# A change to a kernel

A Trainium2 kernel in raw Bass for eight cores. Each change is traced through the code before it is run; then its result is given, and at the end why.

## The inputs

From the reference program:

~~~python
kernel_name = 'mk_seq_preln_d1_jaxref_1024_e22fb6'
def setup_inputs(seed: int = 0):
    np.random.seed(seed)
    _w = jnp.asarray
    def _L0_attn_setup():
        import jax, jax.numpy as jnp
        import numpy as np
        import math
        D_MODEL, HEADS, KQ = (1024, 16, 64)
        B, S = (4, 2048)
        key = jax.random.key(seed)
        k0, k1, k2, k3, k4 = jax.random.split(key, 5)
        scale = D_MODEL ** (-0.5)
        return {'x_BSE': jax.random.normal(k0, (B, S, D_MODEL), dtype=jnp.float32), 'w_q': jax.random.normal(k1, (D_MODEL, HEADS, KQ), dtype=jnp.float32) * scale, 'w_k': jax.random.normal(k2, (D_MODEL, HEADS, KQ), dtype=jnp.float32) * scale, 'w_v': jax.random.normal(k3, (D_MODEL, HEADS, KQ), dtype=jnp.float32) * scale, 'w_o': jax.random.normal(k4, (D_MODEL, HEADS, KQ), dtype=jnp.float32) * scale}
    _L0_attn_in = _L0_attn_setup()
    def _L0_ffn_setup():
        import jax, jax.numpy as jnp
        import numpy as np
        N_HEADS = 4
        RAILS = 64
        RAIL_W = 16
        MULT = 4
        N_EMBD = RAILS * RAIL_W
        B, T = (4, 2048)
        key = jax.random.key(seed)
        k1, k2, k3, k4 = jax.random.split(key, 4)
        x = jax.random.normal(k1, (B, T, N_EMBD), dtype=jnp.float32)
        rail_maker = jax.random.normal(k2, (N_HEADS, RAILS, RAIL_W, RAIL_W), dtype=jnp.float32) * 0.02
        rail_up_proj = jax.random.normal(k3, (N_HEADS, RAILS, RAIL_W * MULT, RAIL_W), dtype=jnp.float32) * 0.02
        w_cproj = jax.random.normal(k4, (N_EMBD, N_EMBD * MULT * N_HEADS), dtype=jnp.float32) * 0.02
        return {'x': x, 'rail_maker': rail_maker, 'rail_up_proj': rail_up_proj, 'w_cproj': w_cproj}
    _L0_ffn_in = _L0_ffn_setup()
    _d = {
        "L0_attn_x_BSE": _L0_attn_in["x_BSE"],
        "L0_attn_w_q": _L0_attn_in["w_q"],
        "L0_attn_w_k": _L0_attn_in["w_k"],
        "L0_attn_w_v": _L0_attn_in["w_v"],
        "L0_attn_w_o": _L0_attn_in["w_o"],
        "L0_ffn_rail_maker": _L0_ffn_in["rail_maker"],
        "L0_ffn_rail_up_proj": _L0_ffn_in["rail_up_proj"],
        "L0_ffn_w_cproj": _L0_ffn_in["w_cproj"],
    }
    _x0 = _d["L0_attn_x_BSE"]
    _d["L0_attn_x_BSE"] = jax.random.normal(jax.random.fold_in(jax.random.key(seed), 1), (16, 2048, 1024), dtype=_x0.dtype)
    del _x0
    return _d
~~~

## The kernel

This version passes the check below.

~~~python
import numpy as np
import ml_dtypes
import concourse.bass as bass
import concourse.mybir as mybir
from concourse.bass_utils import run_bass_kernel_spmd
F32 = mybir.dt.float32
BF16 = mybir.dt.bfloat16
AF = mybir.ActivationFunctionType
ALU = mybir.AluOpType
AX = mybir.AxisListType
S = 2048
E = 1024
NCH = 8
NPAIR = 8
MSHIFT = 60.0
STEPS = [(b, kt) for b in range(4) for kt in range(4 * b + 4)]
NST = len(STEPS)
NIT = NPAIR * NST
DIAG = [i for i, (b, kt) in enumerate(STEPS) if kt >= 4 * b]
BLOCK_END = {i: b for i, (b, kt) in enumerate(STEPS) if kt == 4 * b + 3}
NU = 64
SB = 16512
O_X = 0
O_R = (65536, 98304)
O_SL = (131072, 147456)
O_P = 163840
O_DN = 172032
O_W = 180224
O_STG = 188416
O_XC = 196608
O_MEAN = 204800
O_RS = 206848
O_CONST = 208896
UNIT_MM = {"K": 8, "Q": 8, "V": 32, "NK": 1, "NQ": 1, "BC": 2, "RL": 16, "M": 8, "E": 8, "O": 8}
UNIT_COST = {"K": 4, "Q": 4, "V": 1.3, "NK": 4, "NQ": 4, "BC": 1, "RL": 1, "M": 4, "E": 4, "O": 4}
def pair_units(s, p):
    names = ["K0", "Q0", "K1", "Q1", "NK0", "NQ0", "V0", "K2", "Q2", "NK1", "NQ1", "V1",
             "K3", "Q3", "NK2", "NQ2", "V2", "NK3", "NQ3", "V3"]
    return [(nm[:-1], s, p, int(nm[-1])) for nm in names] + [("BC", s, p, 0)]
def plan(s):
    if s == 0:
        before = []
        names = ["M0", "E0", "M1", "E1", "K0", "Q0", "V0", "M2", "E2", "K1", "Q1", "NK0", "NQ0", "V1",
                 "M3", "E3", "K2", "Q2", "NK1", "NQ1", "V2", "K3", "Q3", "NK2", "NQ2", "NK3", "NQ3", "V3"]
        for nm in names:
            before.append((nm[:-1], s, 0, int(nm[-1])))
        before.append(("BC", s, 0, 0))
    else:
        before = pair_units(s, 0)
    by_step = []
    for p in range(NPAIR - 1):
        us = pair_units(s, p + 1)
        if s == 0 and p == 0:
            us = us + [("RL", 0, 0, i) for i in range(8)]
        items = [(u, j) for u in us for j in range(UNIT_MM[u[0]])]
        total = sum(UNIT_COST[u[0]] for u, j in items)
        width = [512 - 128 * max(0, kt - 4 * b) for b, kt in STEPS]
        chunks = [[] for _ in STEPS]
        done, t, upto = 0.0, 0, width[0] / sum(width)
        for u, j in items:
            while done / total >= upto and t < NST - 1:
                t += 1
                upto += width[t] / sum(width)
            chunks[t].append((u, j))
            done += UNIT_COST[u[0]]
        by_step += chunks
    own = [[] for _ in STEPS]
    for i in range(64):
        own[12 + i * 12 // 64].append((("O", s, 0, i // 8), i % 8))
        own[24 + i * 8 // 64].append((("O", s, 1, i // 8), i % 8))
    for i in range(32):
        own[32 + i * 8 // 32].append((("O", s, 2, i // 8), i % 8))
    own[35] += [(("M", s, 1, 0), j) for j in range(8)]
    own[38] += [(("E", s, 1, 0), j) for j in range(8)]
    by_step += own
    behind = [("O", s, 2, ec) for ec in range(4, 8)] + [("O", s, 3, ec) for ec in range(4)]
    behind += [("M", s, 1, 1)] + [("O", s, 3, ec) for ec in range(4, 8)] + [("E", s, 1, 1)]
    return before, by_step, behind
PLAN = [plan(0), plan(1)]
UID = {}
for _s in range(2):
    _b, _st, _h = PLAN[_s]
    for _u in _b:
        UID[_u] = len(UID)
    for _c in _st:
        for _u, _j in _c:
            if _j == 0:
                UID[_u] = len(UID)
    for _u in _h:
        UID[_u] = len(UID)
NF = len(UID)
def ln_index(s, second, sp):
    return 4 * (2 * s + second) + sp
FF_NORMS = [
    {0: (0, 1, 2), 1: (0, 1, 3), 6: (1, 0, 0), 12: (1, 0, 1), 18: (1, 0, 2), 24: (1, 0, 3)},
    {0: (1, 1, 2), 1: (1, 1, 3)},
]
LN_ORDER = [(s, second, sp) for s in range(2) for second in range(2) for sp in range(4)]
LI = {}
for _s in range(2):
    for _k in sorted(FF_NORMS[_s]):
        LI[FF_NORMS[_s][_k]] = len(LI)
def build_program():
    nc = bass.Bass("TRN2", target_bir_lowering=False)
    xt = nc.dram_tensor("xt", [2, E, S], F32, kind="ExternalInput").ap()
    wqkv = nc.dram_tensor("wqkv", [NPAIR, 3, 128, 1024], F32, kind="ExternalInput").ap()
    wo = nc.dram_tensor("wo", [128, 8192], F32, kind="ExternalInput").ap()
    wcp = nc.dram_tensor("wcp", [16, 128, 8192], F32, kind="ExternalInput").ap()
    mkT = nc.dram_tensor("mkT", [128, 1024], F32, kind="ExternalInput").ap()
    upT = nc.dram_tensor("upT", [128, 4096], F32, kind="ExternalInput").ap()
    y = nc.dram_tensor("y", [2, E, S], F32, kind="ExternalOutput").ap()
    wcpb = nc.dram_tensor("wcpb", [16, 128, 8192], BF16, kind="Internal").ap()
    wob = nc.dram_tensor("wob", [128, 8192], BF16, kind="Internal").ap()
    railsd = nc.dram_tensor("railsd", [128, 4096], BF16, kind="Internal").ap()
    mask_np = np.zeros((128, 2, 128), dtype=ml_dtypes.bfloat16)
    for k in range(128):
        mask_np[k, :, k:] = 1.0
    onesm_np = np.full((128, 128), 1.0 / 1024.0, dtype=ml_dtypes.bfloat16)
    ind_np = np.zeros((128, 2), dtype=ml_dtypes.bfloat16)
    ind_np[0:64, 0] = 1.0
    ind_np[64:128, 1] = 1.0
    sel_np = np.zeros((2, 256), dtype=np.float32)
    sel_np[0, 0:128] = 1.0
    sel_np[1, 128:256] = 1.0
    h_mask = nc.inline_tensor(mask_np.reshape(128, 256), name="c_mask")
    h_onesm = nc.inline_tensor(onesm_np, name="c_onesm")
    h_ind = nc.inline_tensor(ind_np, name="c_ind")
    h_sel = nc.inline_tensor(sel_np, name="c_sel")
    def sb(name, shape, dt, off):
        return nc.alloc_sbuf_tensor_at(name, shape, dt, offset=SB + off)
    xbuf = sb("xbuf", [128, 16384], F32, O_X)
    lnt = [sb("ln1_0", [128, 16384], BF16, O_R[0]), sb("ln1_1", [128, 16384], BF16, O_R[1])]
    avt = [sb("avt_0", [128, 16384], BF16, O_R[1]), sb("avt_1", [128, 16384], BF16, O_R[0])]
    ln2 = [sb("ln2_0", [128, 16384], BF16, O_R[0]), sb("ln2_1", [128, 16384], BF16, O_R[1])]
    mkb = sb("mkb", [128, 1024], BF16, O_R[1] + 12288)
    upb = sb("upb", [128, 4096], BF16, O_R[1] + 14336)
    railt = sb("railt", [128, 4096], BF16, O_R[1] + 22528)
    qs = [sb("qs%d" % i, [128, 2048], BF16, O_SL[i]) for i in range(2)]
    ks = [sb("ks%d" % i, [128, 2048], BF16, O_SL[i] + 4096) for i in range(2)]
    vs = [sb("vs%d" % i, [128, 4096], BF16, O_SL[i] + 8192) for i in range(2)]
    wot = [sb("wot%d" % i, [128, 8192], BF16, O_SL[i]) for i in range(2)]
    wff = [sb("wff%d" % i, [128, 8192], BF16, O_SL[i]) for i in range(2)]
    pt = [sb("pt%d" % i, [128, 1024], BF16, O_P + 2048 * i) for i in range(4)]
    dt_ = [sb("dt%d" % i, [128, 512], F32, O_DN + 4096 * i) for i in range(2)]
    nt = [sb("nt%d" % i, [128, 512], F32, O_DN + 4096 * i + 2048) for i in range(2)]
    hT = [sb("hT0", [128, 4096], BF16, O_P), sb("hT1", [128, 4096], BF16, O_DN)]
    wk = sb("wk", [128, 1024], BF16, O_W)
    wq = sb("wq", [128, 1024], BF16, O_W + 2048)
    wv = sb("wv", [128, 1024], BF16, O_W + 4096)
    sq = [sb("sq%d" % i, [128, 512], BF16, O_W + 6144 + 1024 * i) for i in range(2)]
    rails = sb("rails", [128, 4096], BF16, O_W)
    stg = [sb("stg%d" % i, [128, 512], F32, O_STG + 2048 * i) for i in range(4)]
    xc = sb("xc", [128, 4096], BF16, O_XC)
    mean = sb("mean", [128, 512], F32, O_MEAN)
    rs = sb("rs", [128, 512], F32, O_RS)
    mask2 = sb("mask2", [128, 256], BF16, O_CONST)
    onesm = sb("onesm", [128, 128], BF16, O_CONST + 512)
    ind = sb("ind", [128, 2], BF16, O_CONST + 768)
    crow = sb("crow", [128, 4], F32, O_CONST + 800)
    bias = [sb("bias%d" % i, [128, 8], F32, O_CONST + 832 + 32 * i) for i in range(2)]
    nmx = sb("nmx", [2, 8], F32, O_CONST + 896)
    kmx = sb("kmx", [2, 1], F32, O_CONST + 928)
    pr = sb("pr", [2, 4], F32, O_CONST + 960)
    lpr = sb("lpr", [2, 4], F32, O_CONST + 992)
    bd = sb("bd", [2, 4], F32, O_CONST + 1024)
    sel = sb("sel", [2, 256], F32, O_CONST + 1056)
    psS = nc.alloc_psum_tensor("psS", [128, 2048], F32)
    psA = nc.alloc_psum_tensor("psA", [128, 1024], F32)
    psF = nc.alloc_psum_tensor("psF", [128, 1024], F32)
    def fbank(uid):
        return psF[:, 512 * (uid % 2):512 * (uid % 2) + 512]
    def cbank(n):
        b = n % 3
        return psF[:, 0:512] if b == 2 else psA[:, 512 * b:512 * b + 512]
    lbank = psF[:, 512:1024]
    from contextlib import ExitStack
    stack = ExitStack()
    def sem(name):
        return stack.enter_context(nc.semaphore(name))
    consts_in = sem("consts_in")
    crow_set = sem("crow_set")
    ones_set = sem("ones_set")
    mkup_in = sem("mkup_in")
    rail_st = sem("rail_st")
    rail_ld = sem("rail_ld")
    wob_st = sem("wob_st")
    wo_in = sem("wo_in")
    wcp_st = [sem("wcp_st%d" % i) for i in range(4)]
    w_in = {"K": sem("wk_in"), "Q": sem("wq_in"), "V": sem("wv_in")}
    wff_in = [sem("wff_in0"), sem("wff_in1")]
    x_in = [sem("x_in%d" % i) for i in range(4)]
    st_in = [sem("st_in%d" % i) for i in range(4)]
    y_out = [sem("y_out%d" % i) for i in range(4)]
    f_mm = sem("f_mm")
    f_out = [sem("f_out0"), sem("f_out1")]
    sq_ev = sem("sq_ev")
    km_ev = sem("km_ev")
    pr_ev = sem("pr_ev")
    lpr_ev = sem("lpr_ev")
    bd_ev = sem("bd_ev")
    sc_mm = sem("sc_mm")
    p_exp = sem("p_exp")
    p_mask = sem("p_mask")
    av_blk = sem("av_blk")
    d_cp = sem("d_cp")
    n_cp = sem("n_cp")
    d_rc = sem("d_rc")
    avt_ev = sem("avt_ev")
    ln_cast = sem("ln_cast")
    ln_sq = sem("ln_sq")
    l_mm = sem("l_mm")
    l_mean = sem("l_mean")
    l_var = sem("l_var")
    ln_log = sem("ln_log")
    ln_rs = sem("ln_rs")
    ln_sub = sem("ln_sub")
    ln_done = sem("ln_done")
    r_mm = sem("r_mm")
    gelu = sem("gelu")
    c_mm = sem("c_mm")
    c_add = sem("c_add")
    def slot(s, p):
        return (s + p) % 2
    def wff_of(s, g):
        return wff[(slot(s, 7) + g) % 2]
    def ends(chunk):
        return [u for u, j in chunk if j == UNIT_MM[u[0]] - 1]
    def ln_src(key, c):
        s, second, sp = key
        if s == 1 and not second:
            return stg[c % 4][:]
        return xbuf[:, c * 2048 + sp * 512:c * 2048 + sp * 512 + 512]
    def ln_dst(key, c):
        s, second, sp = key
        t = ln2[s] if second else lnt[s]
        return t[:, c * 2048 + sp * 512:c * 2048 + sp * 512 + 512]
    def diag_index(T):
        return (T // NST) * len(DIAG) + DIAG.index(T % NST)
    def width(it):
        b, kt = STEPS[it % NST]
        return 512 - 128 * max(0, kt - 4 * b)
    def block_index(s, it):
        if 0 <= it < NIT and it % NST in BLOCK_END:
            return (s * NPAIR + it // NST) * 4 + BLOCK_END[it % NST]
        return None
    def wait_unit_out(eng, u):
        eng.wait_ge(f_out[UID[u] % 2], UID[u] // 2 + 1)
    def wait_unit_mm(eng, u):
        eng.wait_ge(f_mm, UID[u] + 1)
    def wait_mean_mm(eng, key):
        if ("M",) + key in UID:
            wait_unit_mm(eng, ("M",) + key)
        else:
            eng.wait_ge(l_mm, 2 * LI[key] + 1)
    def wait_square_mm(eng, key):
        if ("E",) + key in UID:
            wait_unit_mm(eng, ("E",) + key)
        else:
            eng.wait_ge(l_mm, 2 * LI[key] + 2)
    def wait_var(eng, key):
        if ("E",) + key in UID:
            wait_unit_out(eng, ("E",) + key)
        else:
            eng.wait_ge(l_var, LI[key] + 1)
    def tensor(pe):
        def unit(u, j):
            kind, s, p, i = u
            uid = UID[u]
            ps = fbank(uid)
            n = s * NPAIR + p
            end = j == UNIT_MM[kind] - 1
            if j == 0:
                if uid >= 2:
                    pe.wait_ge(f_out[uid % 2], uid // 2)
                if kind in ("K", "Q", "V"):
                    if i == 0:
                        pe.wait_ge(w_in[kind], 16 * (n + 1))
                    if p == 0 and kind == "K":
                        pe.wait_ge(ln_done, 8 * ln_index(s, 0, i) + 8)
            if kind in ("K", "Q"):
                w = wk if kind == "K" else wq
                mm = pe.matmul(ps, w[:, 128 * j:128 * j + 128],
                               lnt[s][:, j * 2048 + i * 512:j * 2048 + i * 512 + 512],
                               start=(j == 0), stop=end)
            elif kind == "V":
                tt, c = divmod(j, 8)
                tok = c * 2048 + i * 512 + tt * 128
                mm = pe.matmul(ps[:, 128 * tt:128 * tt + 128], lnt[s][:, tok:tok + 128],
                               wv[:, 128 * c:128 * c + 128], start=(c == 0), stop=(c == 7))
            elif kind in ("NK", "NQ"):
                nn = n * 8 + 2 * i + (kind == "NQ")
                pe.wait_ge(sq_ev, nn + 1)
                mm = pe.matmul(ps[0:2, :], ind[:], sq[nn % 2][:], start=True, stop=True)
            elif kind == "BC":
                if j == 0:
                    pe.wait_ge(bd_ev, n + 1)
                mm = pe.matmul(ps[:, 4 * j:4 * j + 4], sel[:, 128 * j:128 * j + 128], bd[:, 0:4],
                               start=True, stop=True)
            elif kind == "RL":
                if i == 0 and j == 0:
                    pe.wait_ge(mkup_in, 32)
                g, t = divmod(j, 4)
                G = 4 * i + g
                mm = pe.matmul(ps[32 * t:32 * t + 32, 128 * g:128 * g + 128],
                               mkb[32 * t:32 * t + 32, 32 * G:32 * G + 32],
                               upb[32 * t:32 * t + 32, 128 * G:128 * G + 128],
                               start=True, stop=True, tile_position=(32 * t, 32 * t))
            elif kind == "O":
                if i == 0 and j == 0:
                    pe.wait_ge(wo_in, 16 * (s + 1))
                    pe.wait_ge(avt_ev, (s * NPAIR + 7) * 4 + p + 1)
                mm = pe.matmul(ps, wot[1 - slot(s, 7)][:, 1024 * j + 128 * i:1024 * j + 128 * i + 128],
                               avt[s][:, j * 2048 + p * 512:j * 2048 + p * 512 + 512],
                               start=(j == 0), stop=end)
            else:
                k = ln_index(s, p, i)
                if kind == "M":
                    pe.wait_ge(ln_cast, 8 * k + j + 1)
                else:
                    pe.wait_ge(ln_sq, 8 * k + j + 1)
                mm = pe.matmul(ps, onesm[:], xc[:, 512 * j:512 * j + 512], start=(j == 0), stop=end)
            if end:
                mm.then_inc(f_mm, 1)
        def scores(s, it):
            p, t = divmod(it, NST)
            b, kt = STEPS[t]
            T = s * NIT + it
            w = width(it)
            sl = slot(s, p)
            if t == 0:
                wait_unit_out(pe, ("K", s, p, 3))
                wait_unit_out(pe, ("Q", s, p, 3))
            if it >= 2:
                pe.wait_ge(p_exp, T - 1)
            elif it == 0 and s == 1:
                pe.wait_ge(gelu, 2 * NU)
            for hh in range(2):
                mm = pe.matmul(
                    psS[:, (T % 2) * 1024 + 512 * hh + 512 - w:(T % 2) * 1024 + 512 * hh + 512],
                    ks[sl][64 * hh:64 * hh + 64, 128 * kt:128 * kt + 128],
                    qs[sl][64 * hh:64 * hh + 64, 512 * b + 512 - w:512 * b + 512],
                    start=True, stop=True)
            mm.then_inc(sc_mm, 1)
        def values(s, it):
            p, t = divmod(it, NST)
            b, kt = STEPS[t]
            T = s * NIT + it
            w = width(it)
            bi = (s * NPAIR + p) * 4 + b
            sl = slot(s, p)
            if t == 0:
                wait_unit_out(pe, ("V", s, p, 3))
                wait_unit_out(pe, ("V", s, p, 2))
                if it == 0:
                    pe.wait_ge(ones_set, 2 * (s + 1))
            if kt == 0 and bi > 0:
                pe.wait_ge(d_cp, bi)
                pe.wait_ge(n_cp, bi)
            if kt >= 4 * b:
                pe.wait_ge(p_mask, diag_index(T) + 1)
            elif it >= NIT - 2:
                pe.wait_ge(p_exp, T + 1)
            for hh in range(2):
                mm = pe.matmul(
                    psA[:, 512 * hh + 512 - w:512 * hh + 512],
                    vs[sl][:, 256 * kt + 128 * hh:256 * kt + 128 * hh + 128],
                    pt[T % 4][:, 512 * hh + 512 - w:512 * hh + 512],
                    start=(kt == 0), stop=(kt == 4 * b + 3))
            if kt == 4 * b + 3:
                mm.then_inc(av_blk, 1)
        def rail(s, u, h):
            g, tt = divmod(u, 4)
            G = 2 * g + h
            c = G % 8
            qn = (s * NU + u) * 2 + h
            if qn > s * 2 * NU:
                pe.wait_ge(gelu, qn)
            else:
                pe.wait_ge(p_exp, (s + 1) * NIT)
                pe.wait_ge(rail_ld, 16 * (s + 1))
            if g < 4:
                pe.wait_ge(ln_done, 8 * ln_index(s, 1, tt) + c + 1)
            for t in range(4):
                mm = pe.matmul(psS[:, 512 * t:512 * t + 512],
                               rails[32 * t:32 * t + 32, 128 * G:128 * G + 128],
                               ln2[s][32 * t:32 * t + 32, c * 2048 + tt * 512:c * 2048 + tt * 512 + 512],
                               start=True, stop=True, tile_position=(32 * t, 0))
            mm.then_inc(r_mm, 1)
        def norm_sum(key, square):
            k = ln_index(*key)
            if square:
                pe.wait_ge(l_mean, LI[key] + 1)
            elif LI[key] > 0:
                pe.wait_ge(l_var, LI[key])
            for c in range(NCH):
                pe.wait_ge(ln_sq if square else ln_cast, 8 * k + c + 1)
                mm = pe.matmul(lbank, onesm[:], xc[:, 512 * c:512 * c + 512],
                               start=(c == 0), stop=(c == 7))
            mm.then_inc(l_mm, 1)
        pe.wait_ge(consts_in, 64)
        for s in range(2):
            before, by_step, behind = PLAN[s]
            if s == 1:
                pe.wait_ge(c_add, NU * NCH)
                pe.wait_ge(l_var, 6)
            for u in before:
                for j in range(UNIT_MM[u[0]]):
                    unit(u, j)
            for it in range(NIT + 2):
                if it < NIT:
                    scores(s, it)
                    for u, j in by_step[it]:
                        unit(u, j)
                if it >= 2:
                    values(s, it - 2)
            for u in behind:
                for j in range(UNIT_MM[u[0]]):
                    unit(u, j)
            rail(s, 0, 0)
            rail(s, 0, 1)
            pe.wait_ge(d_cp, (s + 1) * NPAIR * 4)
            pe.wait_ge(n_cp, (s + 1) * NPAIR * 4)
            wait_unit_out(pe, behind[-1])
            wait_unit_out(pe, behind[-2])
            for u in range(NU):
                g, tt = divmod(u, 4)
                if tt == 0:
                    pe.wait_ge(wff_in[(slot(s, 7) + g) % 2], 16 * (8 * s + g // 2 + 1))
                for ec in range(NCH):
                    if ec == 2 and u - 1 in FF_NORMS[s]:
                        norm_sum(FF_NORMS[s][u - 1], True)
                    if ec == 4 and u + 1 < NU:
                        rail(s, u + 1, 0)
                    if ec == 6 and u + 1 < NU:
                        rail(s, u + 1, 1)
                    if ec == 7 and u in FF_NORMS[s]:
                        norm_sum(FF_NORMS[s][u], False)
                    n = (s * NU + u) * NCH + ec
                    if n >= 3:
                        pe.wait_ge(c_add, n - 2)
                    for f in range(8):
                        if ec == 0 and f % 4 == 0:
                            pe.wait_ge(gelu, 2 * (s * NU + u) + 1 + f // 4)
                        mm = pe.matmul(cbank(n),
                                       wff_of(s, g)[:, 1024 * ec + 128 * f:1024 * ec + 128 * f + 128],
                                       hT[u % 2][:, 512 * f:512 * f + 512],
                                       start=(f == 0), stop=(f == 7))
                    mm.then_inc(c_mm, 1)
    def scalar(act):
        def cast(key, c):
            s, second, sp = key
            k = ln_index(*key)
            if c == 0:
                if k > 0:
                    wait_square_mm(act, LN_ORDER[k - 1])
                if second:
                    wait_unit_out(act, ("O", s, sp, 7))
                    wait_unit_out(act, ("O", s, sp, 6))
                elif s == 0:
                    act.wait_ge(x_in[sp], 32)
            if s == 1 and not second:
                m = 16 * sp + c
                act.wait_ge(st_in[m % 4], 16 * (m // 4 + 1))
            act.copy(xc[:, 512 * c:512 * c + 512], ln_src(key, c)).then_inc(ln_cast, 1)
        def mean_out(key, ps, out):
            k = ln_index(*key)
            wait_mean_mm(act, key)
            if k > 0:
                act.wait_ge(ln_done, 8 * k)
            act.copy(mean[:], ps)
            act.activation(rs[:], ps, AF.Square).then_inc(out, 1)
        def rstd(key):
            k = ln_index(*key)
            wait_var(act, key)
            act.activation(rs[:], rs[:], AF.Ln, bias=crow[:, 0:1]).then_inc(ln_log, 1)
            act.wait_ge(ln_log, k + 1)
            act.activation(rs[:], rs[:], AF.Exp, scale=-0.5).then_inc(ln_rs, 1)
        def unit(u):
            kind, s, p, i = u
            uid = UID[u]
            if kind == "K":
                wait_unit_mm(act, u)
                act.copy(ks[slot(s, p)][:, 512 * i:512 * i + 512], fbank(uid)).then_inc(f_out[uid % 2], 1)
            elif kind == "M":
                mean_out((s, p, i), fbank(uid), f_out[uid % 2])
        def bound(s, p):
            n = s * NPAIR + p
            act.wait_ge(pr_ev, n + 1)
            act.activation(lpr[:], pr[:], AF.Ln).then_inc(lpr_ev, 1)
            act.wait_ge(lpr_ev, n + 1)
            act.activation(bd[:], lpr[:], AF.Exp, scale=0.5).then_inc(bd_ev, 1)
        def exps(s, it):
            p, t = divmod(it, NST)
            b, kt = STEPS[t]
            T = s * NIT + it
            w = width(it)
            n = s * NPAIR + p
            if t == 0:
                wait_unit_out(act, ("BC", s, p, 0))
            act.wait_ge(sc_mm, T + 1)
            for hh in range(2):
                ex = act.activation(
                    pt[T % 4][:, 512 * hh + 512 - w:512 * hh + 512],
                    psS[:, (T % 2) * 1024 + 512 * hh + 512 - w:(T % 2) * 1024 + 512 * hh + 512],
                    AF.Exp, bias=bias[n % 2][:, 4 * hh + b:4 * hh + b + 1], scale=0.125)
            ex.then_inc(p_exp, 1)
        def den_out(bi):
            act.wait_ge(av_blk, bi + 1)
            if bi >= 2:
                act.wait_ge(avt_ev, bi - 1)
            act.copy(dt_[bi % 2][0:64, :], psA[64:128, 0:512])
            act.copy(dt_[bi % 2][64:128, :], psA[0:64, 512:1024]).then_inc(d_cp, 1)
        def gelus(s, u, h):
            qn = (s * NU + u) * 2 + h
            act.wait_ge(r_mm, qn + 1)
            if u == 1 and h == 0:
                act.wait_ge(avt_ev, (s + 1) * NPAIR * 4)
            act.activation(hT[u % 2][:, 2048 * h:2048 * h + 2048], psS[:], AF.Gelu).then_inc(gelu, 1)
        act.wait_ge(crow_set, 1)
        for s in range(2):
            before, by_step, behind = PLAN[s]
            for u in before:
                if u[0] == "M":
                    for c in range(NCH):
                        cast((s, 0, u[3]), c)
                if u[0] == "BC":
                    bound(s, 0)
                unit(u)
                if u[0] == "E":
                    rstd((s, 0, u[3]))
            for it in range(NIT + 2):
                p, t = divmod(it, NST)
                if it < NIT:
                    exps(s, it)
                    if p == 7 and 26 <= t < 34:
                        cast((s, 1, 0), t - 26)
                    for u in ends(by_step[it]):
                        unit(u)
                    if p < 7 and (("V", s, p + 1, 3), 16) in by_step[it]:
                        bound(s, p + 1)
                    if p == 7 and t == 39:
                        rstd((s, 1, 0))
                bi = block_index(s, it - 2)
                if bi is not None:
                    den_out(bi)
            for c in range(NCH):
                cast((s, 1, 1), c)
            for u in behind:
                unit(u)
            rstd((s, 1, 1))
            gelus(s, 0, 0)
            gelus(s, 0, 1)
            for u in range(NU):
                if u - 1 in FF_NORMS[s]:
                    rstd(FF_NORMS[s][u - 1])
                if u in FF_NORMS[s]:
                    for c in range(NCH):
                        cast(FF_NORMS[s][u], c)
                if u + 1 < NU:
                    gelus(s, u + 1, 0)
                    gelus(s, u + 1, 1)
                if u in FF_NORMS[s]:
                    mean_out(FF_NORMS[s][u], lbank, l_mean)
    def vector(dve):
        def squares(key):
            k = ln_index(*key)
            wait_mean_mm(dve, key)
            for c in range(NCH):
                dve.tensor_mul(xc[:, 512 * c:512 * c + 512], xc[:, 512 * c:512 * c + 512],
                               xc[:, 512 * c:512 * c + 512]).then_inc(ln_sq, 1)
        def variance(key, ps, out):
            wait_square_mm(dve, key)
            if ("M",) + key in UID:
                wait_unit_out(dve, ("M",) + key)
            else:
                dve.wait_ge(l_mean, LI[key] + 1)
            dve.tensor_tensor(rs[:], ps, rs[:], ALU.subtract).then_inc(out, 1)
        def normed(key, c0, n):
            s, second, sp = key
            k = ln_index(*key)
            if c0 == 0:
                dve.wait_ge(ln_rs, k + 1)
            lag = min(2, n - 1)
            for i in range(n + lag):
                c = c0 + i
                if i < n:
                    if s == 1 and not second:
                        m = 16 * sp + 8 + c
                        dve.wait_ge(st_in[m % 4], 16 * (m // 4 + 1))
                    if 8 * k + c >= 4:
                        dve.wait_ge(ln_done, 8 * k + c - 3)
                    dve.tensor_tensor(stg[c % 4][:], ln_src(key, c), mean[:], ALU.subtract).then_inc(ln_sub, 1)
                c -= lag
                if c >= c0:
                    dve.wait_ge(ln_sub, 8 * k + c + 1)
                    dve.tensor_tensor(ln_dst(key, c), stg[c % 4][:], rs[:], ALU.mult).then_inc(ln_done, 1)
        def unit(u):
            kind, s, p, i = u
            uid = UID[u]
            ps = fbank(uid)
            out = f_out[uid % 2]
            n = s * NPAIR + p
            if kind == "Q":
                wait_unit_mm(dve, u)
                dve.tensor_copy(qs[slot(s, p)][:, 512 * i:512 * i + 512], ps).then_inc(out, 1)
            elif kind == "V":
                wait_unit_mm(dve, u)
                vv = vs[slot(s, p)][:, 1024 * i:1024 * i + 1024].rearrange("p (t c) -> p t c", c=256)
                pv = ps.rearrange("p (t c) -> p t c", c=128)
                dve.tensor_copy(vv[:, :, 0:64], pv[:, :, 0:64])
                dve.tensor_copy(vv[:, :, 192:256], pv[:, :, 64:128]).then_inc(out, 1)
            elif kind in ("NK", "NQ"):
                wait_unit_mm(dve, u)
                col = i + 4 * (kind == "NK")
                dve.reduce_max(nmx[:, col:col + 1], ps[0:2, :], axis=AX.X).then_inc(out, 1)
                if kind == "NQ" and i == 3:
                    wait_unit_out(dve, ("NK", s, p, 3))
                    wait_unit_out(dve, ("NQ", s, p, 3))
                    dve.reduce_max(kmx[:], nmx[:, 4:8], axis=AX.X).then_inc(km_ev, 1)
                    dve.wait_ge(km_ev, n + 1)
                    dve.tensor_scalar(pr[:], nmx[:, 0:4], kmx[:, 0:1], 1e-18,
                                      ALU.mult, ALU.max).then_inc(pr_ev, 1)
            elif kind == "BC":
                wait_unit_mm(dve, u)
                dve.tensor_scalar(bias[n % 2][:], ps[:, 0:8], -0.125, MSHIFT,
                                  ALU.mult, ALU.add).then_inc(out, 1)
            elif kind == "RL":
                wait_unit_mm(dve, u)
                dve.tensor_copy(railt[:, 512 * i:512 * i + 512], ps).then_inc(out, 1)
            elif kind == "O":
                wait_unit_mm(dve, u)
                if i == 0:
                    dve.wait_ge(x_in[p], 32 * (s + 1))
                xx = xbuf[:, i * 2048 + p * 512:i * 2048 + p * 512 + 512]
                dve.tensor_add(xx, xx, ps).then_inc(out, 1)
            elif kind == "M":
                squares((s, p, i))
            elif kind == "E":
                variance((s, p, i), ps, out)
        def mask(s, it):
            T = s * NIT + it
            w = width(it)
            dve.wait_ge(p_exp, T + 1)
            pv = pt[T % 4].ap().rearrange("p (h q) -> p h q", h=2)[:, :, 512 - w:640 - w]
            dve.tensor_tensor(pv, pv, mask2.ap().rearrange("p (h q) -> p h q", h=2),
                              ALU.mult).then_inc(p_mask, 1)
        def num_out(bi):
            dve.wait_ge(av_blk, bi + 1)
            if bi >= 2:
                dve.wait_ge(avt_ev, bi - 1)
            dve.tensor_copy(nt[bi % 2][0:64, :], psA[0:64, 0:512])
            dve.tensor_copy(nt[bi % 2][64:128, :], psA[64:128, 512:1024]).then_inc(n_cp, 1)
        def den_reciprocal(bi, r):
            if r == 0:
                dve.wait_ge(d_cp, bi + 1)
            dve.reciprocal(dt_[bi % 2][:, 128 * r:128 * r + 128],
                           dt_[bi % 2][:, 128 * r:128 * r + 128]).then_inc(d_rc, 1)
        dve.memset(crow[:, 0:1], 1e-5).then_inc(crow_set, 1)
        dve.wait_ge(consts_in, 64)
        for s in range(2):
            before, by_step, behind = PLAN[s]
            for u in before:
                unit(u)
                if u[0] == "E":
                    normed((s, 0, u[3]), 0, 8)
            for it in range(NIT + 2):
                if it >= 1 and (it - 1) % NST in DIAG and it - 1 < NIT:
                    mask(s, it - 1)
                if it < NIT:
                    for u in ends(by_step[it]):
                        unit(u)
                bi = block_index(s, it - 2)
                if bi is not None:
                    num_out(bi)
                for r in range(4):
                    bi = block_index(s, it - 3 - r)
                    if bi is not None:
                        den_reciprocal(bi, r)
            for j, u in enumerate(behind):
                if j < 4:
                    den_reciprocal((s + 1) * NPAIR * 4 - 1, j)
                unit(u)
                if j < 8:
                    normed((s, 1, 0), j, 1)
            for u in range(NU):
                for ec in range(NCH):
                    n = (s * NU + u) * NCH + ec
                    g, tt = divmod(u, 4)
                    xx = xbuf[:, ec * 2048 + tt * 512:ec * 2048 + tt * 512 + 512]
                    dve.wait_ge(c_mm, n + 1)
                    dve.tensor_add(xx, xx, cbank(n)).then_inc(c_add, 1)
                    if u == 0:
                        normed((s, 1, 1), ec, 1)
                    if ec == 2 and u - 1 in FF_NORMS[s]:
                        variance(FF_NORMS[s][u - 1], lbank, l_var)
                    if 3 <= ec < 7 and u - 1 in FF_NORMS[s] and FF_NORMS[s][u - 1][1] == 1:
                        normed(FF_NORMS[s][u - 1], 2 * (ec - 3), 2)
                    if u - 2 in FF_NORMS[s] and FF_NORMS[s][u - 2][1] == 0:
                        normed(FF_NORMS[s][u - 2], ec, 1)
                if u in FF_NORMS[s]:
                    squares(FF_NORMS[s][u])
    def gpsimd(gp):
        def w_load(kind, n):
            i = ("K", "Q", "V").index(kind)
            gp.dma_start((wk, wq, wv)[i][:], wqkv[n % NPAIR, i]).then_inc(w_in[kind], 16)
        def square(u):
            kind, s, p, i = u
            nn = (s * NPAIR + p) * 8 + 2 * i + (kind == "Q")
            wait_unit_out(gp, u)
            if nn >= 2:
                n2, r2 = divmod(nn - 2, 8)
                wait_unit_mm(gp, ("NQ" if r2 % 2 else "NK", n2 // NPAIR, n2 % NPAIR, r2 // 2))
            src = (ks if kind == "K" else qs)[slot(s, p)][:, 512 * i:512 * i + 512]
            gp.tensor_tensor(sq[nn % 2][:], src, src, ALU.mult).then_inc(sq_ev, 1)
        def unit(u):
            kind, s, p, i = u
            if kind in ("K", "Q"):
                square(u)
            if kind in ("K", "Q", "V") and i == 3 and p < 7:
                wait_unit_mm(gp, u)
                w_load(kind, s * NPAIR + p + 1)
        def product(s, bi):
            gp.wait_ge(d_rc, 4 * bi + 4)
            gp.wait_ge(n_cp, bi + 1)
            p, b = divmod(bi - s * NPAIR * 4, 4)
            if s == 0 and p == 3 and b == 0:
                gp.wait_ge(rail_st, 16)
            gp.tensor_tensor(avt[s][:, p * 2048 + b * 512:p * 2048 + b * 512 + 512],
                             nt[bi % 2][:], dt_[bi % 2][:], ALU.mult).then_inc(avt_ev, 1)
        for kind in ("K", "Q", "V"):
            w_load(kind, 0)
        for s in range(2):
            before, by_step, behind = PLAN[s]
            for i in range(2):
                vv = vs[i].ap().rearrange("p (t c) -> p t c", c=256)
                gp.memset(vv[:, :, 64:192], 1.0).then_inc(ones_set, 1)
            for u in before:
                unit(u)
            if s == 0:
                gp.dma_start(mkb[:], mkT).then_inc(mkup_in, 16)
                gp.dma_start(upb[:], upT).then_inc(mkup_in, 16)
            for it in range(NIT):
                p, t = divmod(it, NST)
                for u in ends(by_step[it]):
                    unit(u)
                if s == 0 and t in (6, 26):
                    i = 2 * p + (t == 26)
                    if i >= 4:
                        gp.wait_ge(wcp_st[i % 4], 16 * (i // 4))
                    gp.dma_start(wcpb[i], wcp[i]).then_inc(wcp_st[i % 4], 16)
                if s == 0 and p == 0 and t == 16:
                    gp.dma_start(wob, wo).then_inc(wob_st, 16)
                bi = block_index(s, it - 6)
                if bi is not None:
                    product(s, bi)
            product(s, (s + 1) * NPAIR * 4 - 1)
            if s == 0:
                gp.wait_ge(r_mm, 2 * NU)
                for kind in ("K", "Q", "V"):
                    w_load(kind, NPAIR)
                gp.wait_ge(c_mm, NU * NCH)
    def sync(sy):
        for dst, src in [(onesm, h_onesm), (mask2, h_mask), (ind, h_ind), (sel, h_sel)]:
            sy.dma_start(dst[:], src.ap()).then_inc(consts_in, 16)
        def x_load(s, sp):
            xv = xbuf.ap().rearrange("p (c t) -> p c t", t=2048)
            xr = xt[s].rearrange("(c p) t -> p c t", p=128)
            for h in range(2):
                sy.dma_start(xv[:, 4 * h:4 * h + 4, 512 * sp:512 * sp + 512],
                             xr[:, 4 * h:4 * h + 4, 512 * sp:512 * sp + 512]).then_inc(x_in[sp], 16)
        def stage(key, second_time, c):
            sp = key[2]
            k = ln_index(*key)
            m = 16 * sp + 8 * second_time + c
            if second_time:
                if c < 4:
                    sy.wait_ge(ln_cast, 8 * k + c + 5)
                else:
                    sy.wait_ge(ln_done, 8 * k + c - 3)
            elif c < 4:
                sy.wait_ge(ln_done, 8 * (k - 1) + c + 5)
            else:
                sy.wait_ge(ln_cast, 8 * k + c - 3)
            sy.dma_start(stg[m % 4][:], xt[1, 128 * c:128 * c + 128, 512 * sp:512 * sp + 512]
                         ).then_inc(st_in[m % 4], 16)
        def wff_load(s, g):
            sy.wait_ge(wcp_st[g % 4], 16 * (g // 4 + 1))
            sy.dma_start(wff_of(s, g)[:], wcpb[g]).then_inc(wff_in[(slot(s, 7) + g) % 2], 16)
        for sp in range(4):
            x_load(0, sp)
        for s in range(2):
            before, by_step, behind = PLAN[s]
            if s == 0:
                wait_unit_out(sy, ("RL", 0, 0, 6))
                wait_unit_out(sy, ("RL", 0, 0, 7))
                sy.dma_start(railsd, railt[:]).then_inc(rail_st, 16)
                sy.wait_ge(rail_st, 16)
            wait_unit_mm(sy, ("BC", s, 7, 0))
            sy.dma_start(rails[:], railsd).then_inc(rail_ld, 16)
            sy.wait_ge(av_blk, (s * NPAIR + 7) * 4)
            sy.wait_ge(wob_st, 16)
            sy.dma_start(wot[1 - slot(s, 7)][:], wob).then_inc(wo_in, 16)
            sy.wait_ge(av_blk, (s + 1) * NPAIR * 4)
            wff_load(s, 0)
            wait_unit_mm(sy, ("O", s, 3, 7))
            wff_load(s, 1)
            for u in range(NU):
                g, tt = divmod(u, 4)
                if tt == 0 and 1 <= g < 15:
                    sy.wait_ge(c_mm, (s * NU + u) * NCH)
                    wff_load(s, g + 1)
                if u in FF_NORMS[s] and FF_NORMS[s][u][1] == 0:
                    for c in range(8):
                        stage(FF_NORMS[s][u], 0, c)
                if u - 1 in FF_NORMS[s] and FF_NORMS[s][u - 1][1] == 0:
                    for c in range(8):
                        stage(FF_NORMS[s][u - 1], 1, c)
                if g == 15:
                    for ec in range(NCH):
                        sy.wait_ge(c_add, (s * NU + u) * NCH + ec + 1)
                        sy.dma_start(y[s, 128 * ec:128 * ec + 128, 512 * tt:512 * tt + 512],
                                     xbuf[:, ec * 2048 + tt * 512:ec * 2048 + tt * 512 + 512]
                                     ).then_inc(y_out[tt], 16)
                    if s == 0 and tt > 0:
                        sy.wait_ge(y_out[tt - 1], 128)
                        x_load(1, tt - 1)
            if s == 0:
                sy.wait_ge(y_out[3], 128)
                x_load(1, 3)
        for tt in range(4):
            sy.wait_ge(y_out[tt], 256)
    block = stack.enter_context(nc.Block())
    block.tensor(tensor)
    block.scalar(scalar)
    block.vector(vector)
    block.gpsimd(gpsimd)
    block.sync(sync)
    stack.close()
    return nc
_NC_CACHE = {}
def _get_nc():
    if "nc" not in _NC_CACHE:
        _NC_CACHE["nc"] = build_program()
    return _NC_CACHE["nc"]
def _host_layouts(w_q, w_k, w_v, w_o, rail_maker, rail_up_proj, w_cproj):
    def by_pair(w):
        w = np.asarray(w, dtype=np.float32).reshape(8, 128, 8, 128)
        return w.transpose(2, 1, 0, 3).reshape(NPAIR, 128, 1024)
    wqkv_h = np.ascontiguousarray(np.stack([by_pair(w_k), by_pair(w_q), by_pair(w_v)], axis=1))
    woT = np.asarray(w_o, dtype=np.float32).reshape(E, E).T
    wo_h = np.ascontiguousarray(woT.reshape(8, 128, 1024).transpose(1, 0, 2).reshape(128, 8192))
    wcpT = np.asarray(w_cproj, dtype=np.float32).T
    wcp_h = np.ascontiguousarray(
        wcpT.reshape(16, 8, 128, 8, 128).transpose(0, 2, 3, 1, 4).reshape(16, 128, 8192))
    mk = np.asarray(rail_maker, dtype=np.float32)
    up = np.asarray(rail_up_proj, dtype=np.float32)
    mkT_h = np.zeros((128, 1024), dtype=np.float32)
    upT_h = np.zeros((128, 4096), dtype=np.float32)
    for G in range(32):
        h4, g8 = divmod(G, 8)
        for t in range(4):
            rp = 4 * g8 + t
            r0, r1 = 2 * rp, 2 * rp + 1
            mkT_h[32 * t:32 * t + 16, 32 * G:32 * G + 16] = mk[h4, r0].T
            mkT_h[32 * t + 16:32 * t + 32, 32 * G + 16:32 * G + 32] = mk[h4, r1].T
            upT_h[32 * t:32 * t + 16, 128 * G:128 * G + 64] = up[h4, r0].T
            upT_h[32 * t + 16:32 * t + 32, 128 * G + 64:128 * G + 128] = up[h4, r1].T
    return wqkv_h, wo_h, wcp_h, mkT_h, upT_h
def kernel(L0_attn_x_BSE, L0_attn_w_q, L0_attn_w_k, L0_attn_w_v, L0_attn_w_o,
           L0_ffn_rail_maker, L0_ffn_rail_up_proj, L0_ffn_w_cproj):
    x = np.asarray(L0_attn_x_BSE, dtype=np.float32)
    xt_full = np.ascontiguousarray(x.transpose(0, 2, 1))
    wqkv_h, wo_h, wcp_h, mkT_h, upT_h = _host_layouts(
        L0_attn_w_q, L0_attn_w_k, L0_attn_w_v, L0_attn_w_o,
        L0_ffn_rail_maker, L0_ffn_rail_up_proj, L0_ffn_w_cproj)
    nc = _get_nc()
    in_maps = []
    for c in range(8):
        in_maps.append({
            "xt": np.ascontiguousarray(xt_full[2 * c:2 * c + 2]),
            "wqkv": wqkv_h, "wo": wo_h, "wcp": wcp_h, "mkT": mkT_h, "upT": upT_h,
        })
    res = run_bass_kernel_spmd(nc, in_maps, core_ids=list(range(8)))
    shards = [np.asarray(r["y"]) for r in res.results]
    out = np.concatenate(shards, axis=0)
    return np.ascontiguousarray(out.transpose(0, 2, 1)).astype(np.float32)
~~~

## The check

Each version is built for the chip and then run in the instruction-level simulator with its race detector on. The run must end, and the outputs must be finite and agree with the reference within bounds. A version can fail by a data race, a semaphore race, a deadlock, NaN or inf, wrong values, a read of memory that it has not written, or a refusal by the build. The simulator fills memory that was never written with NaN and refuses most reads of bytes that still belong to an earlier tile.

## Change 1, to the kernel above

~~~diff
--- before.py
+++ after.py
@@ -19,6 +19,10 @@
 DIAG = [i for i, (b, kt) in enumerate(STEPS) if kt >= 4 * b]
 BLOCK_END = {i: b for i, (b, kt) in enumerate(STEPS) if kt == 4 * b + 3}
 NU = 64
+UNITS = [(0, 0), (0, 1), (1, 0), (1, 1), (0, 2), (0, 3), (1, 2), (1, 3)]
+UNITS += [(g, tt) for g in range(2, 16) for tt in range(4)]
+FIRST = {g: UNITS.index((g, 0)) for g in range(16)}
+LAST = {UNITS.index((g, 3)): g for g in range(16)}
 SB = 16512
 O_X = 0
 O_R = (65536, 98304)
@@ -92,8 +96,8 @@
 def ln_index(s, second, sp):
     return 4 * (2 * s + second) + sp
 FF_NORMS = [
-    {0: (0, 1, 2), 1: (0, 1, 3), 6: (1, 0, 0), 12: (1, 0, 1), 18: (1, 0, 2), 24: (1, 0, 3)},
-    {0: (1, 1, 2), 1: (1, 1, 3)},
+    {0: (0, 1, 2), 2: (0, 1, 3), 8: (1, 0, 0), 14: (1, 0, 1), 20: (1, 0, 2), 26: (1, 0, 3)},
+    {0: (1, 1, 2), 2: (1, 1, 3)},
 ]
 LN_ORDER = [(s, second, sp) for s in range(2) for second in range(2) for sp in range(4)]
 LI = {}
@@ -369,7 +373,7 @@
             if kt == 4 * b + 3:
                 mm.then_inc(av_blk, 1)
         def rail(s, u, h):
-            g, tt = divmod(u, 4)
+            g, tt = UNITS[u]
             G = 2 * g + h
             c = G % 8
             qn = (s * NU + u) * 2 + h
@@ -414,17 +418,17 @@
                 if it >= 2:
                     values(s, it - 2)
             for u in behind:
+                if u == ("O", s, 3, 4):
+                    rail(s, 0, 0)
+                if u[0] == "E":
+                    rail(s, 0, 1)
                 for j in range(UNIT_MM[u[0]]):
                     unit(u, j)
-            rail(s, 0, 0)
-            rail(s, 0, 1)
             pe.wait_ge(d_cp, (s + 1) * NPAIR * 4)
             pe.wait_ge(n_cp, (s + 1) * NPAIR * 4)
-            wait_unit_out(pe, behind[-1])
-            wait_unit_out(pe, behind[-2])
             for u in range(NU):
-                g, tt = divmod(u, 4)
-                if tt == 0:
+                g, tt = UNITS[u]
+                if u == FIRST[g]:
                     pe.wait_ge(wff_in[(slot(s, 7) + g) % 2], 16 * (8 * s + g // 2 + 1))
                 for ec in range(NCH):
                     if ec == 2 and u - 1 in FF_NORMS[s]:
@@ -438,6 +442,9 @@
                     n = (s * NU + u) * NCH + ec
                     if n >= 3:
                         pe.wait_ge(c_add, n - 2)
+                    if u == 0 and ec == 1:
+                        wait_unit_out(pe, behind[-1])
+                        wait_unit_out(pe, behind[-2])
                     for f in range(8):
                         if ec == 0 and f % 4 == 0:
                             pe.wait_ge(gelu, 2 * (s * NU + u) + 1 + f // 4)
@@ -458,9 +465,6 @@
                     wait_unit_out(act, ("O", s, sp, 6))
                 elif s == 0:
                     act.wait_ge(x_in[sp], 32)
-            if s == 1 and not second:
-                m = 16 * sp + c
-                act.wait_ge(st_in[m % 4], 16 * (m // 4 + 1))
             act.copy(xc[:, 512 * c:512 * c + 512], ln_src(key, c)).then_inc(ln_cast, 1)
         def mean_out(key, ps, out):
             k = ln_index(*key)
@@ -547,13 +551,13 @@
                 cast((s, 1, 1), c)
             for u in behind:
                 unit(u)
-            rstd((s, 1, 1))
             gelus(s, 0, 0)
             gelus(s, 0, 1)
+            rstd((s, 1, 1))
             for u in range(NU):
                 if u - 1 in FF_NORMS[s]:
                     rstd(FF_NORMS[s][u - 1])
-                if u in FF_NORMS[s]:
+                if u in FF_NORMS[s] and FF_NORMS[s][u][1] == 1:
                     for c in range(NCH):
                         cast(FF_NORMS[s][u], c)
                 if u + 1 < NU:
@@ -680,12 +684,12 @@
                 if j < 4:
                     den_reciprocal((s + 1) * NPAIR * 4 - 1, j)
                 unit(u)
-                if j < 8:
-                    normed((s, 1, 0), j, 1)
+                if 4 <= j < 8:
+                    normed((s, 1, 0), 2 * j - 8, 2)
             for u in range(NU):
                 for ec in range(NCH):
                     n = (s * NU + u) * NCH + ec
-                    g, tt = divmod(u, 4)
+                    g, tt = UNITS[u]
                     xx = xbuf[:, ec * 2048 + tt * 512:ec * 2048 + tt * 512 + 512]
                     dve.wait_ge(c_mm, n + 1)
                     dve.tensor_add(xx, xx, cbank(n)).then_inc(c_add, 1)
@@ -727,6 +731,13 @@
                 gp.wait_ge(rail_st, 16)
             gp.tensor_tensor(avt[s][:, p * 2048 + b * 512:p * 2048 + b * 512 + 512],
                              nt[bi % 2][:], dt_[bi % 2][:], ALU.mult).then_inc(avt_ev, 1)
+        def staged_casts(key):
+            k = ln_index(*key)
+            wait_square_mm(gp, LN_ORDER[k - 1])
+            for c in range(NCH):
+                m = 16 * key[2] + c
+                gp.wait_ge(st_in[m % 4], 16 * (m // 4 + 1))
+                gp.tensor_copy(xc[:, 512 * c:512 * c + 512], stg[c % 4][:]).then_inc(ln_cast, 1)
         for kind in ("K", "Q", "V"):
             w_load(kind, 0)
         for s in range(2):
@@ -755,6 +766,9 @@
                     product(s, bi)
             product(s, (s + 1) * NPAIR * 4 - 1)
             if s == 0:
+                for u in range(NU):
+                    if u in FF_NORMS[s] and FF_NORMS[s][u][1] == 0:
+                        staged_casts(FF_NORMS[s][u])
                 gp.wait_ge(r_mm, 2 * NU)
                 for kind in ("K", "Q", "V"):
                     w_load(kind, NPAIR)
@@ -805,10 +819,10 @@
             wait_unit_mm(sy, ("O", s, 3, 7))
             wff_load(s, 1)
             for u in range(NU):
-                g, tt = divmod(u, 4)
-                if tt == 0 and 1 <= g < 15:
+                g, tt = UNITS[u]
+                if u - 1 in LAST and LAST[u - 1] < 14:
                     sy.wait_ge(c_mm, (s * NU + u) * NCH)
-                    wff_load(s, g + 1)
+                    wff_load(s, LAST[u - 1] + 2)
                 if u in FF_NORMS[s] and FF_NORMS[s][u][1] == 0:
                     for c in range(8):
                         stage(FF_NORMS[s][u], 0, c)
~~~

### Trace

1. The diff, in order.
 - `UNITS`, `FIRST` and `LAST` reorder the 64 feed-forward units, so u=0..7 are (0,0),(0,1),(1,0),(1,1),(0,2),(0,3),(1,2),(1,3).
 - `FF_NORMS` keys move to 0, 2, 8, 14, 20, 26.
 - `rail` takes its (g, tt) from `UNITS`.
 - TensorE: `rail(s,0,0)` moves before `("O",s,3,4)` and `rail(s,0,1)` before E (psS). The two `wait_unit_out` on `behind[-1]` and `behind[-2]` move from before the u loop to `u == 0 and ec == 1` (psF).
 - ScalarE: the staged cast goes, and `rstd((s,1,1))` follows the two gelus.
 - VectorE: `normed((s,1,0), 2*j-8, 2)` at j=4..7.
 - GpSimd: new `staged_casts` reads stg, writes xc and increments `ln_cast`.
 - Sync: weight loads follow `LAST`.

2. Unit order and weights. Does a load overwrite wff still in use? `LAST` is {5:0, 7:1, 11:2, ...}. At u=6 sync waits for c_mm 48, which covers units 0..5, so g=0 is finished before group 2 lands in its slot. At u=8 it waits for 64, so g=1 is finished before group 3. The last load has LAST=13, giving group 15. TensorE waits for `wff_in` at FIRST[1]=2 and FIRST[2]=8. These loads are sound.

3. Norms against the new order. Key (s,1,2) is cast at u=0 and normed at u=1; `rail` for u=4 (tt=2) is issued during u=3. Key (s,1,3) is cast at u=2 and normed at u=3; `rail` for u=5 is issued during u=4, and its `ln_done` wait covers it. The adds into xbuf for tt=2 and tt=3 come at u=4 and u=5, after the VectorE subtractions that read those columns. The tt=1 norm runs at u=0 ahead of the u=1 add. No wrong residual is read.

4. Early rails. Could they deadlock? `rail(s,0,0)` needs p_exp at (s+1)*NIT, rail_ld, and ln_done 8k+1. VectorE gives the last at j=4, right after O(s,3,0), which TensorE has already issued. `rail(s,0,1)` needs the first gelu; ScalarE reaches it after `unit(M)`, and M precedes these rails on TensorE. E then needs ln_sq from VectorE's squares at j=8. Nothing loops back. The gelu write to hT0 covers the pt bytes; r_mm follows all value matmuls, which the Trainium skill says start and complete in program order on TensorE. psS is free by the p_exp wait.

5. Two-wide norm. With n=2 the lag is 1: subtract c0, subtract c0+1 then multiply c0, then multiply c0+1. Waits on ln_sub and on ln_done 8k+c-3 are kept, and all eight chunks are done by j=7, before M's mean_out wants ln_done. This closes.

6. `staged_casts`. Two engines now increment `ln_cast`: is the count ambiguous? For key (1,0,0), k=8, GpSimd first waits for the square matmuls of LN_ORDER[7]=(0,1,3), which needed every ScalarE increment up to 64. ScalarE's next casts, for (1,1,0), wait for the square matmuls of (1,0,3). The orders are chained. Both operands are in SBUF, so the engine may reach them. stg waits on st_in, and stage refills wait on ln_cast. xc is free by the square-matmul wait.

7. The moved waits. They guarded psF before the first projection matmuls. The question is which bank `ec == 0` writes before the wait at `ec == 1`. `cbank(n)` uses `b = n % 3` and gives `psF[:, 0:512] if b == 2`. For s=0, n=0: psA bank 0, covered by the retained d_cp and n_cp waits. n=1 and n=2 come after the moved wait. That sequence is clean.

8. For s=1, n = 64*8 = 512, and 512 = 3*170 + 2, so b=2: the ec=0 matmuls write psF[:, 0:512] ahead of the moved wait. Who used that bank last? `fbank` uses uid % 2, so UIDs must be counted. Sequence 0 has 29 before, 7*21+8=155 in steps, 22 own (20 O, M, E), 14 behind: 220. Sequence 1 has 21+147+22+14=204. NF=424, so E(1,1,1) is 423 (odd, the upper bank) and O(1,3,7) is 422 (even, psF[:, 0:512]).

9. Is the VectorE read of unit 422, `dve.tensor_add(xx, xx, ps)`, ordered before the n=512 matmul by something else?
 - E at j=0 waits for `f_out[1]` at 211, which is unit 421, O(1,3,6).
 - E's ln_sq waits are met by squares at VectorE j=8, while unit 422 is evacuated at j=12.
 - `c_add` at n-2=510 was met in sequence 0.
 - gelu 129 and 130 come from ScalarE after M and depend on r_mm only.
 - `wff_in[0]` at 144 comes from `wff_load(1,0)`, issued after av_blk and before sync's wait on O(1,3,7).
 - d_cp and n_cp concern psA.
 None follows the even bank's f_out. The two `wait_unit_out` lines that stood before the u loop did this job, `wait_unit_out(pe, behind[-2])` by waiting on unit 422 itself.

10. TensorE therefore may start overwriting psF bank 0 while VectorE still reads O(1,3,7) from it. Only E's eight matmuls stand between them, and that is timing, not a semaphore. The skill's PSUM page calls a TensorE write against a VectorE read of one bank and quadrant a collision that hardware does not arbitrate.

11. Weighing. Reordering, early rails, staged casts and weight loads close on their waits. The one open access is the n=512 write to psF[:, 0:512] in sequence 1 against the add for unit 422, unordered by any wait on every run. Values may well be right in simulated time, but a race detector should report the unordered pair. The forecast is a data race in PSUM.

Verdict before the run: it fails with a data race (chance of passing: 5 in 100).

### Result

The version failed with a data race.

~~~text
PsumBankConflict: PSUM bank conflict (core 0): PE WRITE(psF) and the earlier DVE READ(psF) both use PSUM bank 6, partitions 0-31, and nothing orders them: the earlier instruction is DVE instruction #1926 and engine PE is only synchronized with DVE instructions through #1925.
Prior Instruction I-26370 : DVE TensorTensor out=[dt.float32@xbuf_43_set+15872:[[16384, 128], [1, 512]]] in=[dt.float32@xbuf_43_set+15872:[[16384, 128], [1, 512]], dt.float32@psF_set:[[1024, 128], [1, 512]]] op=AluOpType.add  update:S[f_out0]++1
Current Instruction I-14163 :  PE Matmult out=[dt.float32@psF_set:[[1024, 128], [1, 512]]] in=[dt.bfloat16@hT0_71_set:[[4096, 128], [1, 512]], dt.bfloat16@wff0_61_set:[[8192, 128], [1, 128]]] start_tensor_calc=True stop_tensor_calc=False tile_size=(128, 128) tile_position=(0, 0) 
~~~

## Trying a fix

Steps 8 and 9 found this. PSUM bank 6 is psF[:, 0:512]. DVE #1926, writing xbuf+15872, evacuates O(1,3,7); PE, synchronized only through #1925, writes n=512 with wff0 and hT0. Sequence 1 needs the moved waits at ec=0; sequence 0 can keep ec=1.

~~~diff
--- before.py
+++ after.py
@@ -443,5 +443,5 @@
                     if n >= 3:
                         pe.wait_ge(c_add, n - 2)
-                    if u == 0 and ec == 1:
+                    if u == 0 and ec == 1 - s:
                         wait_unit_out(pe, behind[-1])
                         wait_unit_out(pe, behind[-2])
~~~

In sequence 1 the first projection now waits for f_out of units 422 and 423, so the bank 6 read precedes the write. VectorE reaches both without needing that projection, so no cycle forms. Sequence 0 starts in psA and first writes psF at n=2, after its ec=1 wait. The run had already passed sequence 0's feed-forward part; a hidden fault in sequence 1's tail is the remaining, small risk. Chance of passing: 93 in 100.

The patched version passed the check.

The pass confirms that in sequence 1 the wait on unit 422 now precedes the n=512 write; the patched version was not run on a chip. It cures the fault and keeps sequence 0's later waits. "Sequence 1 needs the moved waits at ec=0" is false in its plural: `psF[:, 0:512]` needs only `wait_unit_out(pe, behind[-2])`. The wait on `behind[-1]`, for the upper bank, came along and gives up that overlap with E.

## Why change 1 failed

The rule is in `cbank(n)` and the PSUM page of the Trainium skill: PSUM must be guarded by bank and quadrant, and the bank follows the running n, which goes on from sequence 0 into sequence 1. Before the change the n=512 write used the same bank, but both waits stood ahead of the u loop.

Nothing orders the failing pair on a chip either. By the same page, the two accesses at once raise `PSUM_COLLISION` and spoil the read; whether they overlap in time was not tested.

The trace in hindsight. The forecast was right, and for the real cause: steps 8 and 9 decided it, and their counts hold.

Step 10 is false in "Only E's eight matmuls stand between them": `rail(s,0,1)` is issued before E, so its four matmuls and its gelu wait stand there too. That wait does not cover unit 422, so the finding holds.

The doubts about reordered units, early rails, the two-wide norm and the staged casts closed in steps 2 to 6. The patched version keeps all of them and passed in the simulator.

To carry over. When a wait is moved into a loop that rotates PSUM banks by a running index, compute the bank of the first trip in every outer pass: here 512 is not a multiple of 3, so the second sequence started in a different bank from the first.
